# A change to a kernel

A Trainium2 kernel in Tile for eight cores. Each change is traced through the code before it is run; then its result is given, and at the end why.

## The inputs

From the reference program:

~~~python
kernel_name = 'mk_xattn_seq_d2_seqx_r4_074207'
~~~

The reference program's inputs, by name, type and shape, before any split over the cores:

~~~text
x: bfloat16 [2, 512, 1024]
ctx_4096: bfloat16 [2, 1024, 1024]
fside_BxSxS_0: bfloat16 [2, 512, 512]
L1_xattn_W1: bfloat16 [6, 6]
L1_xattn_g1: bfloat16 [6]
L1_xattn_b1: bfloat16 [6]
L1_xattn_W2: bfloat16 [3, 6]
L1_xattn_g2: bfloat16 [3]
L1_xattn_b2: bfloat16 [3]
L1_xattn_W3: bfloat16 [1, 3]
L1_xattn_g3: bfloat16 [1]
L1_xattn_b3: bfloat16 [1]
~~~

## The kernel

This version passes the check below.

~~~python
import functools
from concourse import bass, mybir
from concourse.libnrt import PhysicalAddress, get_dma_mask_from_physical, logical_to_physical_core_id
dt = mybir.dt
Alu = mybir.AluOpType
Act = mybir.ActivationFunctionType
AX = mybir.AxisListType
F32, BF, U16 = dt.float32, dt.bfloat16, dt.uint16
P = 128
BIG = float(2.0**100)
TINY = 1e-20
EPS = 1e-5
PI = 3.14159265358979
NTOT = 2 * 1024 * 30
def input_shard_spec():
    return {
        "ctx_4096": (("core_a",), None, None),
        "x": (("core_a",), None, ("core_b", "hbm")),
    }
@functools.cache
def _phys(node):
    return [logical_to_physical_core_id(lg, node, trn_type="TRN2") for lg in range(128)]
def _to(arm, sem, src, dst, j, engines=15, skip=0):
    ph = _phys(arm.node_id_4 & 1)
    lg = arm.logical % 128
    me, pd = ph[lg], ph[lg ^ j]
    free = get_dma_mask_from_physical(me, pd) & ~skip
    use = [e for e in range(16) if free >> e & 1]
    first = 2 * (lg % 8) % len(use)
    use = (use[first:] + use[:first])[:engines]
    assert len(use) == engines
    pa = PhysicalAddress.from_phys(pd)
    return bass.RemoteDMATransfer(
        dma_engine_mask=sum(1 << e for e in use),
        srcs=[bass.Src(src)],
        dsts=[bass.Dst(dst, rid=pa.rid, pnc=pa.pnc, write_sem=sem.sem)],
    )
POOL = [mybir.EngineType.Pool]
def to_rank0(tc, cc, sems, pieces, token, marks):
    for arm in tc.SwitchCoreId(POOL, n=256):
        r = arm.logical % 8
        if r == 0:
            continue
        for sem, piece, mark in zip(sems, pieces, marks):
            data = _to(arm, sem, piece[:, 0], piece[:, r], r, 2)
            cc.remote_dma_fused([data, _to(arm, sem, token, mark, 0, 14, data.dma_engine_mask)])
    for sem, piece, mark in zip(sems, pieces, marks):
        cc.wait_inc(sem, 14, acquire=[piece[:, 1:8], mark], expected_ns=3000)
ORD = (0, 2, 1, 3)
class Gather:
    def __init__(self, tc, cc, sems, full):
        self.tc, self.cc, self.sems, self.full = tc, cc, sems, full
    def _across(self, arm, h):
        f = self.full
        self.cc.remote_dma_fused([_to(arm, self.sems[h], f[:, h, 0], f[:, h, 1], 2)])
    def _pair(self, arm, h):
        f = self.full
        src, dst = (f[:, h, i : i + 2].rearrange("p a b -> p (a b)") for i in (0, 2))
        self.cc.remote_dma_fused([_to(arm, self.sems[2 + h], src, dst, 1)])
    def _wait(self, i, acquire):
        self.cc.wait_inc(self.sems[i], 15, acquire=[acquire], expected_ns=2000)
    def first(self):
        for arm in self.tc.SwitchCoreId(POOL, n=256):
            self._across(arm, 0)
        self._wait(0, self.full[:, 0, 1])
    def second(self):
        for arm in self.tc.SwitchCoreId(POOL, n=256):
            self._pair(arm, 0)
            self._across(arm, 1)
        self._wait(2, self.full[:, 0, 2:4].rearrange("p a b -> p (a b)"))
        self._wait(1, self.full[:, 1, 1])
    def third(self):
        for arm in self.tc.SwitchCoreId(POOL, n=256):
            self._pair(arm, 1)
        self._wait(3, self.full[:, 1, 2:4].rearrange("p a b -> p (a b)"))
def merge(*chains):
    cur = [[next(c), i, c] for i, c in enumerate(chains)]
    while cur:
        cur.sort(key=lambda e: e[:2])
        try:
            cur[0][0] = next(cur[0][2])
        except StopIteration:
            cur.pop(0)
def kernel(tc, ins, outs):
    nc = tc.nc
    x, ctx, fs, out = ins["x"], ins["ctx_4096"], ins["fside_BxSxS_0"], outs[0]
    V, S, G, T = nc.vector, nc.scalar, nc.gpsimd, nc.tensor
    with (
        tc.sbuf_pool(name="cst", bufs=1) as cp,
        tc.sbuf_pool(name="big", bufs=1) as bp,
        tc.sbuf_pool(name="big2", bufs=4) as bp2,
        tc.sbuf_pool(name="wrk", bufs=2) as wp,
        tc.psum_pool(name="psS", bufs=2) as ps2,
        tc.psum_pool(name="psq", bufs=2) as psq,
        tc.psum_pool(name="psw", bufs=2) as ps1,
    ):
        _n = [0]
        def ct(shape, d=F32, pool=cp):
            _n[0] += 1
            return pool.tile(shape, d, name=f"t{_n[0]}")
        def w(shape, d=F32):
            return ps1.tile(shape, d, name="w", tag="w")
        def wq(shape, d=F32):
            return psq.tile(shape, d, name="q", tag="q")
        pid = nc.sync.partition_id()
        b0 = pid % 2
        b1 = (pid // 2) % 2
        x_bf = ct([P, 4, 256], BF)
        w0 = ct([P, 4, 512], BF)
        w1 = ct([P, 4, 512], BF)
        prm_b = ct([P, 77], BF)
        cball = bp.tile([P, 4, 8, 256], BF, name="cball", tag="big")
        cb = [cball[:, j] for j in range(4)]
        for s in range(4):
            j0, j1 = ORD[s] & 1, ORD[s] >> 1
            off = 256 * (2 * (j1 + b1 * (1 - 2 * j1)) + j0 + b0 * (1 - 2 * j0))
            nc.sync.dma_start(out=cb[s], in_=ctx[0, :, bass.ds(off, 256)].rearrange("(k p) c -> p k c", p=P))
        nc.sync.dma_start(out=x_bf[:], in_=x[0].rearrange("(t p) c -> p t c", p=P))
        nc.sync.dma_start(out=w0[:], in_=fs[0].rearrange("(t p) c -> p t c", p=P))
        nc.sync.dma_start(out=w1[:], in_=fs[1].rearrange("(t p) c -> p t c", p=P))
        o = 0
        for nm, n in (("W1", 36), ("g1", 6), ("b1", 6), ("W2", 18), ("g2", 3), ("b2", 3), ("W3", 3), ("g3", 1), ("b3", 1)):
            t = ins["L1_xattn_" + nm]
            ap = t[:, :].flatten() if len(t.shape) == 2 else t[:]
            nc.sync.dma_start(out=prm_b[:, o : o + n], in_=ap.unsqueeze(0).broadcast_to([P, n]))
            o += n
        io = ct([P, P])
        G.iota(io[:], [[1, P]], base=0, channel_multiplier=0, allow_small_or_imprecise_dtypes=True)
        iob = ct([P, P], BF)
        G.iota(iob[:], [[1, P]], base=0, channel_multiplier=0, allow_small_or_imprecise_dtypes=True)
        pc = ct([P, 1])
        G.iota(pc[:], [[0, 1]], base=0, channel_multiplier=1, allow_small_or_imprecise_dtypes=True)
        nhalf = ct([P, P])
        G.memset(nhalf[:], -0.5)
        nhalfb = ct([P, P], BF)
        G.memset(nhalfb[:], -0.5)
        ones = ct([P, P])
        G.memset(ones[:], 1.0)
        ident = ct([P, P], BF)
        V.tensor_scalar(ident[:], io[:], pc[:, 0:1], None, op0=Alu.is_equal)
        J = ct([P, 64], BF)
        V.tensor_tensor(J[:], ident[:, 0:64], ident[:, 64:128], op=Alu.add)
        Jm = ct([P, 64], BF)
        V.tensor_copy(Jm[:], J[:])
        V.memset(Jm[:, 60:64], 0.0)
        identf = ct([64, 64])
        V.tensor_scalar(identf[:], io[0:64, 0:64], pc[0:64, 0:1], None, op0=Alu.is_equal)
        sphp = ct([P, 3, 64], BF)
        V.memset(sphp[:], 0.0)
        blk = ct([P, P])
        st3 = ct([P, 2])
        V.memset(st3[:], 0.0)
        hm = ct([P, 2])
        V.tensor_scalar(hm[:, 0:1], pc[:], 64.0, None, op0=Alu.is_lt)
        V.tensor_scalar(hm[:, 1:2], pc[:], 64.0, None, op0=Alu.is_ge)
        Jh = ct([P, 2, 64], BF)
        for h in range(2):
            V.tensor_scalar(Jh[:, h], J[:], hm[:, h : h + 1], None, op0=Alu.mult)
            V.tensor_scalar(blk[:, 64 * h : 64 * h + 64], ones[:, 0:64], hm[:, h : h + 1], 1.0 / NTOT, op0=Alu.mult, op1=Alu.mult)
        attx = ct([P, 2, 32], BF)
        G.memset(attx[:], 0.0)
        lox = ct([P, 4, 32], BF)
        G.memset(lox[:], 0.0)
        hix = ct([P, 4, 32], BF)
        G.memset(hix[:], 0.0)
        R = ct([P, 32, 64], BF)
        G.memset(R[:], 0.0)
        Y = [ct([P, 2, 4, 512], BF) for _ in range(5)]
        sta = [ct([P, 8, k]) for k in (6, 4, 2)]
        gath = ct([P, 4, 8, 256], BF)
        token = ct([P, 16], BF)
        G.memset(token[:], 0.0)
        marks = [ct([P, 16], BF) for _ in range(4)]
        with tc.collective(
            replica_groups=[list(range(8))],
            shared_outs=[t[:] for t in Y + sta + marks + [gath]],
            sems=27,
        ) as cc:
            Sp = [ps2.tile([P, 1024], F32, name="Sp", tag="S") for _ in range(2)]
            cen = ct([P, 2, 3])
            xtab = ct([P, 8, 3], BF)
            rl = ct([P, 4, 256], BF)
            prm = ct([P, 77])
            pW1 = prm[:, 0:36].rearrange("p (o i) -> p o i", o=6)
            pg1, pb1 = prm[:, 36:42], prm[:, 42:48]
            pW2 = prm[:, 48:66].rearrange("p (q o) -> p q o", q=3)
            pg2, pb2, pW3, pg3, pb3 = prm[:, 66:69], prm[:, 69:72], prm[:, 72:75], prm[:, 75:76], prm[:, 76:77]
            v = [[ct([P, 8]) for _ in range(4)] for _ in range(2)]
            idx = [ct([P, 32], U16) for _ in range(2)]
            mask = [ct([P, 1024], BF) for _ in range(2)]
            def warm(n):
                d = w([P, 4, 128])
                for _ in range(n):
                    T.matmul(d[:], iob[:], iob[:].unsqueeze(1).broadcast_to([P, 4, 128]), start=True, stop=True)
            def scores(j):
                for t in range(2):
                    o_ = Sp[t][:, j * 256 : (j + 1) * 256]
                    for k in range(8):
                        T.matmul(o_, cb[0][:, k, t * 128 : (t + 1) * 128], cb[j][:, k, :], start=(k == 0 and j % 2 == 0), stop=False)
            def norms(j, rows, stop=False):
                for t in range(2):
                    for i, s_ in enumerate(rows):
                        lh = nhalf if s_.dtype == F32 else nhalfb
                        T.matmul(Sp[t][:, j * 256 : (j + 1) * 256], lh[:], s_, start=False, stop=stop and i == len(rows) - 1)
            def split(s_):
                hi_, lo_ = ct([P, 256], BF), ct([P, 256], BF)
                S.copy(hi_[:], s_)
                G.tensor_tensor(lo_[:], s_, hi_[:], op=Alu.subtract)
                return [hi_[:], lo_[:]]
            def chain_s():
                yield 10.0
                warm(8)
                yield 13.0
                sq = [bp2.tile([P, 8, 256], F32, name="sq", tag="sq") for _ in range(4)]
                sqa = [ct([P, 256]) for _ in range(4)]
                S.activation(sq[0][:], cb[0], Act.Square)
                scores(0)
                n = 4
                while n:
                    G.tensor_tensor(sq[0][:, 0:n], sq[0][:, 0:n], sq[0][:, n : 2 * n], op=Alu.add)
                    n //= 2
                for j in (1, 2):
                    S.activation(sq[j][:], cb[j], Act.Square)
                    scores(j)
                    V.tensor_reduce(sqa[j][:], sq[j][:].rearrange("p k c -> p c k"), axis=AX.X, op=Alu.add)
                s3 = sq[3]
                scores(3)
                S.activation(s3[:, 0:4], cb[3][:, 0:4], Act.Square)
                s1 = split(sqa[1][:])
                s0 = split(sq[0][:, 0])
                S.activation(s3[:, 4:8], cb[3][:, 4:8], Act.Square)
                V.tensor_reduce(sqa[3][:], s3[:].rearrange("p k c -> p c k"), axis=AX.X, op=Alu.add)
                norms(1, s1)
                norms(0, s0, True)
                s2 = split(sqa[2][:])
                S.activation(rl[:, 0:2], x_bf[:, 0:2], Act.Relu, scale=99.0)
                G.tensor_tensor(rl[:, 0:2], rl[:, 0:2], x_bf[:, 0:2], op=Alu.add)
                S.activation(rl[:, 2:4], x_bf[:, 2:4], Act.Relu, scale=99.0)
                yield 23.0
                norms(2, s2)
                norms(3, [sqa[3][:]], True)
                yield 24.2
                for t in range(2):
                    sa = bp2.tile([P, 2, 1024], F32, name="Sa", tag="sq")
                    Sa.append([sa[:, i] for i in range(2)])
                for t in range(2):
                    V.max(v[t][0][:], Sp[t][:])
                    V.match_replace(Sa[t][0], v[t][0][:], Sp[t][:], -BIG)
                    yield 27.3 + 2.3 * t
                    S.activation(mask[t][:], Sa[t][0], Act.Relu, scale=-1.0 / BIG)
                for t in range(2):
                    V.max_index(idx[t][:, 0:8], v[t][0][:], Sp[t][:])
                yield 31.9
                xtp = w([P, 8, 3])
                for a in range(8):
                    T.matmul(xtp[:, a, :], cb[a // 2][0:3, 0, (a % 2) * 128 : (a % 2) * 128 + 128], ident[0:3, 0:3], start=True, stop=True)
                S.copy(xtab[:], xtp[:])
                S.copy(cen[:], xtp[:, 0:2, :])
            Sa = []
            lo_u = [ct([P, 32], U16) for _ in range(2)]
            hi_u = [ct([P, 32], U16) for _ in range(2)]
            lo = [ct([P, 32], BF) for _ in range(2)]
            hi = [ct([P, 32], BF) for _ in range(2)]
            xyz = ct([P, 3, 2, 30])
            def knock(t, r):
                if 1 <= r < 3:
                    V.match_replace(Sa[t][r % 2], v[t][r][:], Sa[t][(r - 1) % 2], -BIG)
            def passes(t, r):
                s0, n = r * 8, (8 if r < 3 else 6)
                if r:
                    src = Sa[t][(r - 1) % 2]
                    V.max(v[t][r][:], src)
                    V.max_index(idx[t][:, s0 : s0 + 8], v[t][r][:], src)
                knock(t, r)
                sl = slice(s0, s0 + n)
                V.tensor_scalar(lo_u[t][:, sl], idx[t][:, sl], 127, None, op0=Alu.bitwise_and)
                V.tensor_scalar(hi_u[t][:, sl], idx[t][:, sl], 7, None, op0=Alu.logical_shift_right)
                V.tensor_copy(lo[t][:, sl], lo_u[t][:, sl])
                V.tensor_copy(hi[t][:, sl], hi_u[t][:, sl])
            def fetch1(t, r):
                s0, n = r * 8, (8 if r < 3 else 6)
                lbp = ps2.tile([P, 8, P], F32, name="lbp", tag="S")
                for i in range(n):
                    T.matmul(lbp[:, i, :], lo[t][:, s0 + i : s0 + i + 1].broadcast_to([P, P]), ident[:], start=True, stop=True)
                lbs = wp.tile([P, 8, P], BF, name="lbs", bufs=3)
                S.copy(lbs[:, 0:n, :], lbp[:, 0:n, :])
                return lbs
            def fetch2(t, r, lbs):
                s0, n = r * 8, (8 if r < 3 else 6)
                sl = slice(s0, s0 + n)
                oh = wp.tile([P, 8, P], BF, name="oh")
                V.tensor_scalar(oh[:, 0:n, :], lbs[:, 0:n, :], pc[:, 0:1], None, op0=Alu.is_equal)
                vp = w([P, 8, 8, 3])
                for i in range(n):
                    T.matmul(vp[:, i], oh[:, i, :], xtab[:], start=True, stop=True)
                ah = wp.tile([P, 8, 8], F32, name="ah")
                V.tensor_tensor(
                    ah[:, 0:n, :],
                    hi[t][:, sl].unsqueeze(2).broadcast_to([P, n, 8]),
                    io[:, 0:8].unsqueeze(1).broadcast_to([P, n, 8]),
                    op=Alu.is_equal,
                )
                return vp, ah
            def fetch3(t, r, vp, ah):
                s0, n = r * 8, (8 if r < 3 else 6)
                sl = slice(s0, s0 + n)
                va = wp.tile([P, 3, 8, 8], F32, name="va")
                V.tensor_tensor(
                    va[:, :, 0:n, :],
                    vp[:, 0:n].rearrange("p s a c -> p c s a"),
                    ah[:, 0:n, :].unsqueeze(1).broadcast_to([P, 3, n, 8]),
                    op=Alu.mult,
                )
                V.tensor_reduce(xyz[:, :, t, sl], va[:, :, 0:n, :], axis=AX.X, op=Alu.add)
            def neighbours(t0):
                todo = [(t, r) for r in range(4) for t in range(2)]
                n = len(todo)
                st = []
                for i in range(n + 3):
                    if i < n:
                        passes(*todo[i])
                        st.append(fetch1(*todo[i]))
                        t0 += 0.35 if i < 2 else 3.75 if i < 6 else 2.6
                        yield t0
                    if 2 <= i < n + 2:
                        st[i - 2] = fetch2(*todo[i - 2], st[i - 2])
                        t0 += 0.55
                        yield t0
                    if i >= 3:
                        fetch3(*todo[i - 3], *st[i - 3])
                        t0 += 0.55
                        yield t0
            AttT = ct([P, 8, 256], BF)
            K1a = ct([P, 6, 64], BF)
            K1b = ct([64, 6, 64], BF)
            K2 = ct([P, 3, 4, 64], BF)
            K3 = ct([P, 2, 64], BF)
            g1c, b1c = ct([P, 3]), ct([P, 3])
            g2c, b2c = ct([P, 2]), ct([P, 2])
            def chain_k():
                yield 34.0
                G.tensor_copy(prm[:], prm_b[:])
                H = (slice(0, 64), slice(64, 128))
                sb = ct([P, 6])
                A = ct([P, 6, 3])
                G.tensor_tensor(sb[:], pW1[:, :, 3], pW1[:, :, 4], op=Alu.add)
                G.tensor_tensor(sb[:], sb[:], pW1[:, :, 5], op=Alu.add)
                G.tensor_scalar(sb[:], sb[:], 1.0 / 3.0, None, op0=Alu.mult)
                G.tensor_tensor(A[:], pW1[:, :, 0:3], pW1[:, :, 3:6], op=Alu.add)
                G.tensor_tensor(A[:], A[:], sb[:].unsqueeze(2).broadcast_to([P, 6, 3]), op=Alu.subtract)
                G.tensor_scalar(A[:, :, 1:3], A[:, :, 1:3], 2.0, None, op0=Alu.mult)
                Ac = ct([P, 6])
                w2c = ct([P, 3, 4])
                w3c = ct([P, 2])
                for t_ in (w2c, g2c, b2c, w3c):
                    G.memset(t_[:], 0.0)
                for h in range(2):
                    G.tensor_copy(Ac[H[h]], A[H[h], :, h])
                    G.tensor_copy(g1c[H[h]], pg1[H[h]].rearrange("p (t h) -> p h t", h=2)[:, h])
                    G.tensor_copy(b1c[H[h]], pb1[H[h]].rearrange("p (t h) -> p h t", h=2)[:, h])
                    G.tensor_copy(w2c[H[h], :, 0:3], pW2[H[h]].rearrange("p q (t h) -> p h t q", h=2)[:, h])
                    n2 = 2 - h
                    for c_, p_ in ((g2c, pg2), (b2c, pb2), (w3c, pW3)):
                        G.tensor_copy(c_[H[h], 0:n2], p_[H[h], h : h + 2 * n2 - 1 : 2])
                Jp, Jl = Jm[:].unsqueeze(1), Jm[0:64].unsqueeze(1)
                G.tensor_tensor(K1a[:], Jp.broadcast_to([P, 6, 64]), Ac[:].unsqueeze(2).broadcast_to([P, 6, 64]), op=Alu.mult)
                G.tensor_tensor(K1b[:], Jl.broadcast_to([64, 6, 64]), A[0:64, :, 2].unsqueeze(2).broadcast_to([64, 6, 64]), op=Alu.mult)
                w2v = w2c[:].rearrange("p t q -> p (t q)")
                G.tensor_tensor(
                    K2[:].rearrange("p t q s -> p (t q) s"), Jp.broadcast_to([P, 12, 64]), w2v.unsqueeze(2).broadcast_to([P, 12, 64]), op=Alu.mult
                )
                G.tensor_tensor(K3[:], Jp.broadcast_to([P, 2, 64]), w3c[:].unsqueeze(2).broadcast_to([P, 2, 64]), op=Alu.mult)
            hots = []
            TA = 31.3 + 30.0
            done = []
            def chain_a():
                t0 = 31.3
                yield t0
                for t0 in neighbours(t0):
                    yield t0
                done.append(t0)
                pre = ct([P, 1])
                S.activation(pre[:], ones[:, 0:1], Act.Sqrt)
                rel = ct([P, 3, 2, 30])
                V.tensor_tensor(rel[:], xyz[:], cen[:].rearrange("p t c -> p c t").unsqueeze(3).broadcast_to([P, 3, 2, 30]), op=Alu.subtract)
                rf = rel[:].rearrange("p c t s -> p c (t s)")
                X_, Y_, Z_ = rf[:, 0], rf[:, 1], rf[:, 2]
                xab = ct([P, 60])
                S.activation(xab[:], X_, Act.Abs)
                sq3 = ct([P, 3, 60])
                V.tensor_tensor(sq3[:], rf, rf, op=Alu.mult)
                neg = ct([P, 60])
                sgn = ct([P, 60])
                off = ct([P, 60])
                G.tensor_scalar(neg[:], X_, 0.0, None, op0=Alu.is_lt)
                G.tensor_scalar(off[:], Y_, 0.0, PI, op0=Alu.is_ge, op1=Alu.mult)
                G.tensor_scalar(sgn[:], neg[:], -2.0, 1.0, op0=Alu.mult, op1=Alu.add)
                G.tensor_scalar(off[:], off[:], 1.0, -PI / 2, op0=Alu.mult, op1=Alu.add)
                G.tensor_tensor(off[:], off[:], neg[:], op=Alu.mult)
                s2 = ct([P, 60])
                r2 = ct([P, 60])
                RT = ct([P, 3, 60])
                V.tensor_tensor(s2[:], sq3[:, 0], sq3[:, 1], op=Alu.add)
                V.tensor_tensor(r2[:], s2[:], sq3[:, 2], op=Alu.add)
                V.tensor_scalar(RT[:, 0], s2[:], TINY, None, op0=Alu.max)
                V.tensor_scalar(RT[:, 1], r2[:], TINY, None, op0=Alu.max)
                V.scalar_tensor_tensor(RT[:, 2], s2[:], TINY, sq3[:, 2], op0=Alu.max, op1=Alu.add)
                SQ = ct([P, 3, 60])
                S.activation(SQ[:], RT[:], Act.Sqrt)
                S.copy(sphp[:, 0, 0:60], SQ[:, 1])
                yield t0 + 2.2
                den = ct([P, 2, 60])
                V.tensor_tensor(den[:, 0], xab[:], SQ[:, 0], op=Alu.add)
                V.tensor_tensor(den[:, 1], SQ[:, 2], SQ[:, 0], op=Alu.add)
                rat = ct([P, 2, 60])
                rec = ct([P, 2, 60])
                V.reciprocal(rec[:], den[:])
                V.tensor_tensor(rat[:], rec[:], rf[:, 1:3], op=Alu.mult)
                at = ct([P, 2, 60])
                S.activation(at[:], rat[:], Act.Arctan)
                yield t0 + 4.4
                V.scalar_tensor_tensor(sphp[:, 1, 0:60], r2[:], TINY, at[:, 1], op0=Alu.is_ge, op1=Alu.mult)
                ph = ct([P, 60])
                V.tensor_tensor(ph[:], at[:, 0], sgn[:], op=Alu.mult)
                V.tensor_tensor(ph[:], ph[:], off[:], op=Alu.add)
                V.scalar_tensor_tensor(sphp[:, 2, 0:60], s2[:], TINY, ph[:], op0=Alu.is_ge, op1=Alu.mult)
                def all_reduce(st, buf, sem):
                    inc = cc.remote_dma_broadcast_einops(buf[:], st[:], remote_sem=sem, repeat="R p f -> S p R f")
                    cc.wait_inc(sem, inc if isinstance(inc, int) else 16, acquire=[buf[:]], expected_ns=2500)
                def sum_up(buf, k, tp):
                    rs = ct([P, k])
                    V.tensor_reduce(rs[:], buf[:].rearrange("p r k -> p k r"), axis=AX.X, op=Alu.add)
                    T.matmul(tp, blk[:], rs[:], start=True, stop=True)
                def affine(mv, g, b, n):
                    st = ct([P, 2 * n])
                    V.tensor_copy(st[:], mv)
                    m, e2 = st[:, 0:n], st[:, n : 2 * n]
                    mm = ct([P, n])
                    V.tensor_tensor(mm[:], m, m, op=Alu.mult)
                    var = ct([P, n])
                    V.tensor_tensor(var[:], e2, mm[:], op=Alu.subtract)
                    ve = ct([P, n])
                    V.tensor_scalar(ve[:], var[:], 0.0, EPS, op0=Alu.max, op1=Alu.add)
                    rs = ct([P, n])
                    if n == 1:
                        G.tensor_tensor(rs[:], ve[:], nhalf[:, 0:1], op=Alu.pow)
                    else:
                        sd = ct([P, n])
                        S.activation(sd[:], ve[:], Act.Sqrt)
                        V.reciprocal(rs[:], sd[:])
                    sc = ct([P, n])
                    V.tensor_tensor(sc[:], rs[:], g, op=Alu.mult)
                    mc = ct([P, n])
                    V.tensor_tensor(mc[:], m, sc[:], op=Alu.mult)
                    sh = ct([P, n])
                    V.tensor_tensor(sh[:], b, mc[:], op=Alu.subtract)
                    return sc, sh
                MA = ps2.tile([P, 1024], F32, name="MA", tag="S")
                MB = ps2.tile([P, 1024], F32, name="MB", tag="S")
                T.matmul(MA[:, 0:128], sphp[:, 0:2].rearrange("p c s -> p (c s)"), ident[:], start=True, stop=True)
                T.matmul(MA[0:64, 128:256], sphp[:, 2], ident[:], start=True, stop=True)
                spT = ct([P, 2, 128], BF)
                S.copy(spT[:, 0], MA[:, 0:128])
                V.tensor_copy(spT[0:64, 1], MA[0:64, 128:256])
                H1 = MA[:, 512:896].rearrange("p (t n) -> p t n", t=3)
                for ot in range(3):
                    T.matmul(H1[:, ot], K1a[:, 2 * ot : 2 * ot + 2].rearrange("p o s -> p (o s)"), spT[:, 0], start=True, stop=False)
                    T.matmul(H1[:, ot], K1b[:, 2 * ot : 2 * ot + 2].rearrange("p o s -> p (o s)"), spT[0:64, 1], start=False, stop=True)
                yield t0 + 6.6
                junk = ct([P, 3, 128], BF)
                st1 = ct([P, 6])
                V.tensor_reduce(st1[:, 0:3], H1, axis=AX.X, op=Alu.add)
                for ot in range(3):
                    S.activation(junk[:, ot], H1[:, ot], Act.Square, accum_out=st1[:, 3 + ot : 4 + ot])
                all_reduce(st1, sta[0], cc.sems[20])
                yield t0 + 8.6
                sum_up(sta[0], 6, MA[:, 256:262])
                sc1, sh1 = affine(MA[:, 256:262], g1c[:], b1c[:], 3)
                yield t0 + 10.6
                z1 = ct([P, 3, 128])
                u1 = ct([P, 3, 128], BF)
                H2 = MB[:, 0:256].rearrange("p (t n) -> p t n", t=2)
                for ot in range(3):
                    S.activation(z1[:, ot], H1[:, ot], Act.Identity, scale=sc1[:, ot : ot + 1], bias=sh1[:, ot : ot + 1])
                    V.scalar_tensor_tensor(u1[:, ot], z1[:, ot], 0.2, z1[:, ot], op0=Alu.mult, op1=Alu.max)
                for q in range(2):
                    for ot in range(3):
                        T.matmul(H2[:, q], K2[:, ot, 2 * q : 2 * q + 2].rearrange("p q s -> p (q s)"), u1[:, ot], start=(ot == 0), stop=(ot == 2))
                yield t0 + 12.0
                st2 = ct([P, 4])
                V.tensor_reduce(st2[:, 0:2], H2, axis=AX.X, op=Alu.add)
                for q in range(2):
                    S.activation(junk[:, q], H2[:, q], Act.Square, accum_out=st2[:, 2 + q : 3 + q])
                all_reduce(st2, sta[1], cc.sems[21])
                yield t0 + 14.8
                sum_up(sta[1], 4, MB[:, 256:260])
                sc2, sh2 = affine(MB[:, 256:260], g2c[:], b2c[:], 2)
                yield t0 + 16.6
                z2 = ct([P, 2, 128])
                u2 = ct([P, 2, 128], BF)
                H3 = MB[0:64, 512:640]
                for q in range(2):
                    S.activation(z2[:, q], H2[:, q], Act.Identity, scale=sc2[:, q : q + 1], bias=sh2[:, q : q + 1])
                    V.scalar_tensor_tensor(u2[:, q], z2[:, q], 0.2, z2[:, q], op0=Alu.mult, op1=Alu.max)
                for q in range(2):
                    T.matmul(H3, K3[:, q], u2[:, q], start=(q == 0), stop=(q == 1))
                yield t0 + 17.8
                V.tensor_reduce(st3[0:64, 0:1], H3, axis=AX.X, op=Alu.add)
                S.activation(junk[0:64, 0], H3, Act.Square, accum_out=st3[0:64, 1:2])
                all_reduce(st3, sta[2], cc.sems[22])
                yield t0 + 20.2
                sum_up(sta[2], 2, MB[:, 640:642])
                sc3, sh3 = affine(MB[:, 640:642], pg3, pb3, 1)
                yield t0 + 22.0
                warm(6)
                z3 = ct([64, 128])
                u3 = ct([64, 128])
                V.tensor_scalar(z3[:], H3, sc3[0:64, 0:1], sh3[0:64, 0:1], op0=Alu.mult, op1=Alu.add)
                V.scalar_tensor_tensor(u3[:], z3[:], 0.2, z3[:], op0=Alu.mult, op1=Alu.max)
                T.matmul(MB[:, 704:768], u3[:], identf[:], start=True, stop=True)
                lg = MB[:, 704:764].rearrange("p (t s) -> p t s", t=2)
                yield t0 + 22.8
                warm(5)
                nm = ct([P, 2])
                V.tensor_reduce(nm[:], lg, axis=AX.X, op=Alu.max, negate=True)
                ex = ct([P, 2, 30])
                zs = ct([P, 2])
                for t in range(2):
                    S.activation(ex[:, t], lg[:, t], Act.Exp, bias=nm[:, t : t + 1], accum_out=zs[:, t : t + 1])
                rz = ct([P, 2])
                V.reciprocal(rz[:], zs[:])
                yield t0 + 23.8
                for t in range(2):
                    V.tensor_scalar(attx[:, t, 0:30], ex[:, t], rz[:, t : t + 1], None, op0=Alu.mult)
                aTp = MA[:, 320:384]
                for r in range(4):
                    T.matmul(MA[32 * r : 32 * r + 32, 320:384], attx[:, r // 2], Jh[:, r % 2], start=True, stop=True)
                warm(4)
                aT = ct([P, 64], BF)
                S.copy(aT[:], aTp)
                yield t0 + 24.6
                ahT, BT = hots
                for r in range(4):
                    g = slice(32 * r, 32 * r + 32)
                    V.tensor_tensor(R[g, 8 * r : 8 * r + 8], ahT[g], aT[g].unsqueeze(1).broadcast_to([32, 8, 64]), op=Alu.mult)
                yield t0 + 26.0
                AttV = AttT[:].rearrange("p a (r n) -> p n r a", r=4)
                for q in range(4):
                    dp = w([P, 16, 4, 8])
                    for i in range(16):
                        n4 = q * 16 + i
                        T.matmul(dp[:, i], BT[:, n4, :], R[:, :, n4], start=True, stop=True)
                    for r in range(4):
                        (S.copy if r % 2 else V.tensor_copy)(AttV[:, q * 16 : q * 16 + 16, r], dp[:, :, r])
            fin = []
            def chain_c():
                tc0 = TA + 0.3
                yield tc0
                for t in range(2):
                    for h in range(2):
                        G.tensor_scalar(lox[:, 2 * t + h, 0:30], lo[t][:, 0:30], hm[:, h : h + 1], None, op0=Alu.mult)
                        G.tensor_scalar(hix[:, 2 * t + h, 0:30], hi[t][:, 0:30], hm[:, h : h + 1], None, op0=Alu.mult)
                yield tc0 + 3
                loT = ct([P, 64])
                hiT = ct([P, 64], BF)
                for s_, d_ in ((lox, loT), (hix, hiT)):
                    tp = w([P, 64])
                    T.matmul(tp[:], s_[:].rearrange("p r j -> p (r j)"), J[:], start=True, stop=True)
                    S.copy(d_[:], tp[:])
                yield tc0 + 4.6
                ahT = ct([P, 8, 64], BF)
                BT = bp.tile([P, 64, P], BF, name="BT", tag="big")
                hots.extend((ahT, BT))
                V.tensor_tensor(
                    ahT[:],
                    hiT[:].unsqueeze(1).broadcast_to([P, 8, 64]),
                    iob[:, 0:8].unsqueeze(2).broadcast_to([P, 8, 64]),
                    op=Alu.is_equal,
                )
                n4 = 0
                for at_, dve, pool in (
                    (5.5, 5, 1), (6.2, 0, 1), (6.8, 4, 1), (7.3, 8, 1), (8.7, 0, 1), (9.3, 3, 1), (10.0, 0, 2), (11.0, 0, 1),
                    (11.8, 4, 1), (12.7, 8, 1), (14.5, 0, 1), (15.2, 3, 1), (16.5, 0, 2), (18.4, 8, 3), (22.4, 3, 0), (23.0, 64, 0),
                ):
                    yield TA + at_
                    for eng, k in ((V, dve), (G, pool)):
                        for _ in range(k):
                            if n4 < 64:
                                eng.tensor_scalar(BT[:, n4], iob[:], loT[:, n4 : n4 + 1], None, op0=Alu.is_equal)
                                n4 += 1
            Wt = [ct([P, 4, 512], BF) for _ in range(2)]
            M = ct([P, 8, 256], BF)
            def turn(i, c0=0, c1=4):
                for c in range(c0, c1):
                    wps = wq([P, 512], BF)
                    for o4 in range(4):
                        T.transpose(wps[:, o4 * 128 : o4 * 128 + 128], (w0, w1)[i][:, o4, c * 128 : c * 128 + 128], ident[:])
                    S.copy(Wt[i][:, c, :], wps[:])
            def left(m, pts, rl, wt, dst):
                yp = wq([P, 512])
                for c in range(4):
                    if c >= 2:
                        T.matmul(yp[:], pts[:, c, m * 128 : m * 128 + 128], wt[:, c, :], start=False, stop=False)
                    T.matmul(yp[:], rl[:, c, m * 128 : m * 128 + 128], wt[:, c, :], start=(c == 0), stop=(c == 3))
                    if c == 1:
                        yield
                S.activation(dst[:, m, 0], yp[:], Act.Copy, scale=0.01 / 9.0)
                yield
            def all_of(g):
                for _ in g:
                    pass
            ga = [Gather(tc, cc, cc.sems[4 * i : 4 * i + 4], Y[i]) for i in range(5)]
            def chain_p():
                yield 22.9
                turn(0, 0, 2)
                yield 24.5
                turn(0, 2, 4)
                all_of(left(0, x_bf, rl, Wt[0], Y[0]))
                yield 28.0
                ga[0].first()
                all_of(left(1, x_bf, rl, Wt[0], Y[0]))
                turn(1)
                yield 30.0
                ga[0].second()
                yield 32.0
                ga[0].third()
            def chain_m():
                for t in range(2):
                    yield (27.9, 32.4)[t]
                    for q in range(2):
                        mp = w([P, 4, P])
                        for i in range(4):
                            k = q * 4 + i
                            T.matmul(mp[:, i, :], mask[t][:, k * 128 : k * 128 + 128], ident[:], start=True, stop=(k != t))
                            if k == t:
                                T.matmul(mp[:, i, :], ident[:], ident[:], start=False, stop=True)
                        S.copy(M[:, q * 4 : q * 4 + 4, t * 128 : t * 128 + 128], mp[:])
            def mix(q, o4, k, y, rhs, stop):
                T.matmul(
                    q[:, o4 % 2],
                    y[:, k % 2, k // 2, o4 * 128 : o4 * 128 + 128],
                    rhs[:, k, :],
                    start=False,
                    stop=stop,
                )
            def open_mix(pts, y, rhs, own=(0, 1)):
                qs = []
                for b in range(2):
                    q = wq([P, 2, 256])
                    for o4 in (2 * b, 2 * b + 1):
                        T.matmul(q[:, o4 % 2], ident[:], pts[:, o4, :], start=(o4 % 2 == 0), stop=False)
                        for k in own:
                            mix(q, o4, k, y, rhs, False)
                    qs.append(q)
                return qs
            def chain_b():
                pts = x_bf
                tb = 35.4
                for blk in range(4):
                    yield tb - 1.5
                    npts = ct([P, 4, 256], BF)
                    nrl = ct([P, 4, 256], BF) if blk < 3 else None
                    qs = open_mix(pts, Y[blk], M)
                    for o4 in range(4):
                        yield tb + 0.2 + 0.9 * o4
                        b, c = o4 // 2, slice(o4, o4 + 1)
                        for k in range(2, 8):
                            mix(qs[b], o4, k, Y[blk], M, o4 % 2 == 1 and k == 7)
                        if o4 % 2:
                            c = slice(2 * b, 2 * b + 2)
                            S.copy(npts[:, c], qs[b][:])
                            if blk < 3:
                                S.activation(nrl[:, c], qs[b][:], Act.Relu, scale=99.0)
                                if b == 0:
                                    G.tensor_tensor(nrl[:, c], nrl[:, c], npts[:, c], op=Alu.add)
                    pts = npts
                    if blk < 3:
                        yield tb + 4.6
                        for i, _ in enumerate(left(0, npts, nrl, Wt[1], Y[blk + 1])):
                            yield tb + 5.4 + i
                        g = left(1, npts, nrl, Wt[1], Y[blk + 1])
                        next(g)
                        yield tb + 7.4
                        ga[blk + 1].first()
                        all_of(g)
                        yield tb + 9.0
                        ga[blk + 1].second()
                        yield tb + 11.0
                        ga[blk + 1].third()
                    else:
                        for m in range(2):
                            yield tb + 4.6 + 0.3 * m
                            xp = wq([P, 512], BF)
                            for c in range(4):
                                T.transpose(xp[:, c * 128 : c * 128 + 128], npts[:, c, m * 128 : m * 128 + 128], ident[:])
                            S.copy(Y[4][:, m, 0], xp[:])
                        yield tb + 5.8
                        ga[4].first()
                        ga[4].second()
                        yield tb + 9.0
                        ga[4].third()
                    tb += 13.4
                fin.append(pts)
            fin = []
            with tc.manual_schedule():
                merge(chain_s(), chain_a(), chain_p(), chain_m(), chain_k(), chain_b(), chain_c())
            pts = fin[0]
            for o4 in range(4):
                q = wq([P, 2, 256])
                T.matmul(q[:, o4 % 2], ident[:], pts[:, o4, :], start=True, stop=False)
                for k in range(8):
                    mix(q, o4, k, Y[4], AttT, k == 7)
                S.copy(gath[:, o4, 0], q[:, o4 % 2])
            to_rank0(tc, cc, cc.sems[23:27], [gath[:, c] for c in range(4)], token[:], [m[:] for m in marks])
        with tc.If(pid == 0):
            for c in range(4):
                nc.sync.dma_start(out=out[:, c * 128 : c * 128 + 128, :].rearrange("b p (r n) -> p b r n", r=4), in_=gath[:, c].rearrange("p (b r) n -> p b r n", b=2))
~~~

## The check

Each version is built for the chip and then run in the instruction-level simulator with its race detector on. The run must end, and the outputs must be finite and agree with the reference within bounds. A version can fail by a data race, a semaphore race, a deadlock, NaN or inf, wrong values, a read of memory that it has not written, or a refusal by the build. The simulator fills memory that was never written with NaN and refuses most reads of bytes that still belong to an earlier tile. Tile gives a tile its slot at its first write; tiles of one tag take their slots in the order in which the code first writes them, while other ready work may be reordered; a deadlock over slots is found when the kernel is built.

## Change 1, to the kernel above

~~~diff
--- before.py
+++ after.py
@@ -148,8 +148,9 @@
         sphp = ct([P, 3, 64], BF)
         V.memset(sphp[:], 0.0)
         blk = ct([P, P])
-        st3 = ct([P, 2])
-        V.memset(st3[:], 0.0)
+        st3 = [ct([P, 1]) for _ in range(2)]
+        for t in st3:
+            V.memset(t[:], 0.0)
         hm = ct([P, 2])
         V.tensor_scalar(hm[:, 0:1], pc[:], 64.0, None, op0=Alu.is_lt)
         V.tensor_scalar(hm[:, 1:2], pc[:], 64.0, None, op0=Alu.is_ge)
@@ -166,7 +167,7 @@
         R = ct([P, 32, 64], BF)
         G.memset(R[:], 0.0)
         Y = [ct([P, 2, 4, 512], BF) for _ in range(5)]
-        sta = [ct([P, 8, k]) for k in (6, 4, 2)]
+        sta = [ct([P, 8, k]) for k in (3, 3, 2, 2, 1, 1)]
         gath = ct([P, 4, 8, 256], BF)
         token = ct([P, 16], BF)
         G.memset(token[:], 0.0)
@@ -174,7 +175,7 @@
         with tc.collective(
             replica_groups=[list(range(8))],
             shared_outs=[t[:] for t in Y + sta + marks + [gath]],
-            sems=27,
+            sems=30,
         ) as cc:
             Sp = [ps2.tile([P, 1024], F32, name="Sp", tag="S") for _ in range(2)]
             cen = ct([P, 2, 3])
@@ -246,7 +247,7 @@
                 for t in range(2):
                     V.max(v[t][0][:], Sp[t][:])
                     V.match_replace(Sa[t][0], v[t][0][:], Sp[t][:], -BIG)
-                    yield 27.3 + 2.3 * t
+                    yield 27.2 + 2.5 * t
                     S.activation(mask[t][:], Sa[t][0], Act.Relu, scale=-1.0 / BIG)
                 for t in range(2):
                     V.max_index(idx[t][:, 0:8], v[t][0][:], Sp[t][:])
@@ -371,14 +372,13 @@
                 )
                 G.tensor_tensor(K3[:], Jp.broadcast_to([P, 2, 64]), w3c[:].unsqueeze(2).broadcast_to([P, 2, 64]), op=Alu.mult)
             hots = []
-            TA = 31.3 + 30.0
-            done = []
+            TA = 64.2
             def chain_a():
                 t0 = 31.3
                 yield t0
                 for t0 in neighbours(t0):
                     yield t0
-                done.append(t0)
+                t0 = TA
                 pre = ct([P, 1])
                 S.activation(pre[:], ones[:, 0:1], Act.Sqrt)
                 rel = ct([P, 3, 2, 30])
@@ -424,21 +424,24 @@
                 V.tensor_tensor(ph[:], at[:, 0], sgn[:], op=Alu.mult)
                 V.tensor_tensor(ph[:], ph[:], off[:], op=Alu.add)
                 V.scalar_tensor_tensor(sphp[:, 2, 0:60], s2[:], TINY, ph[:], op0=Alu.is_ge, op1=Alu.mult)
-                def all_reduce(st, buf, sem):
-                    inc = cc.remote_dma_broadcast_einops(buf[:], st[:], remote_sem=sem, repeat="R p f -> S p R f")
-                    cc.wait_inc(sem, inc if isinstance(inc, int) else 16, acquire=[buf[:]], expected_ns=2500)
-                def sum_up(buf, k, tp):
-                    rs = ct([P, k])
-                    V.tensor_reduce(rs[:], buf[:].rearrange("p r k -> p k r"), axis=AX.X, op=Alu.add)
-                    T.matmul(tp, blk[:], rs[:], start=True, stop=True)
-                def affine(mv, g, b, n):
-                    st = ct([P, 2 * n])
-                    V.tensor_copy(st[:], mv)
-                    m, e2 = st[:, 0:n], st[:, n : 2 * n]
+                def all_reduce(st, i):
+                    for h in range(2):
+                        sem, buf = cc.sems[20 + 2 * i + h], sta[2 * i + h]
+                        inc = cc.remote_dma_broadcast_einops(buf[:], st[h][:], remote_sem=sem, repeat="R p f -> S p R f")
+                        cc.wait_inc(sem, inc if isinstance(inc, int) else 16, acquire=[buf[:]], expected_ns=2500)
+                def affine(i, n, mv, g, b):
+                    def mean(h):
+                        rs = ct([P, n])
+                        V.tensor_reduce(rs[:], sta[2 * i + h][:].rearrange("p r k -> p k r"), axis=AX.X, op=Alu.add)
+                        o_ = mv[:, h * n : h * n + n]
+                        T.matmul(o_, blk[:], rs[:], start=True, stop=True)
+                        return o_
+                    m = ct([P, n])
+                    V.tensor_copy(m[:], mean(0))
                     mm = ct([P, n])
-                    V.tensor_tensor(mm[:], m, m, op=Alu.mult)
+                    V.tensor_tensor(mm[:], m[:], m[:], op=Alu.mult)
                     var = ct([P, n])
-                    V.tensor_tensor(var[:], e2, mm[:], op=Alu.subtract)
+                    V.tensor_tensor(var[:], mean(1), mm[:], op=Alu.subtract)
                     ve = ct([P, n])
                     V.tensor_scalar(ve[:], var[:], 0.0, EPS, op0=Alu.max, op1=Alu.add)
                     rs = ct([P, n])
@@ -451,66 +454,67 @@
                     sc = ct([P, n])
                     V.tensor_tensor(sc[:], rs[:], g, op=Alu.mult)
                     mc = ct([P, n])
-                    V.tensor_tensor(mc[:], m, sc[:], op=Alu.mult)
+                    V.tensor_tensor(mc[:], m[:], sc[:], op=Alu.mult)
                     sh = ct([P, n])
                     V.tensor_tensor(sh[:], b, mc[:], op=Alu.subtract)
                     return sc, sh
                 MA = ps2.tile([P, 1024], F32, name="MA", tag="S")
                 MB = ps2.tile([P, 1024], F32, name="MB", tag="S")
                 T.matmul(MA[:, 0:128], sphp[:, 0:2].rearrange("p c s -> p (c s)"), ident[:], start=True, stop=True)
-                T.matmul(MA[0:64, 128:256], sphp[:, 2], ident[:], start=True, stop=True)
+                T.matmul(MB[0:64, 128:256], sphp[:, 2], ident[:], start=True, stop=True)
                 spT = ct([P, 2, 128], BF)
                 S.copy(spT[:, 0], MA[:, 0:128])
-                V.tensor_copy(spT[0:64, 1], MA[0:64, 128:256])
-                H1 = MA[:, 512:896].rearrange("p (t n) -> p t n", t=3)
+                V.tensor_copy(spT[0:64, 1], MB[0:64, 128:256])
+                S.activation(pre[:], ones[:, 0:1], Act.Sqrt)
+                H1 = [MA[:, 384:512], MA[:, 512:640], MA[:, 640:768]]
                 for ot in range(3):
-                    T.matmul(H1[:, ot], K1a[:, 2 * ot : 2 * ot + 2].rearrange("p o s -> p (o s)"), spT[:, 0], start=True, stop=False)
-                    T.matmul(H1[:, ot], K1b[:, 2 * ot : 2 * ot + 2].rearrange("p o s -> p (o s)"), spT[0:64, 1], start=False, stop=True)
+                    T.matmul(H1[ot], K1a[:, 2 * ot : 2 * ot + 2].rearrange("p o s -> p (o s)"), spT[:, 0], start=True, stop=False)
+                    T.matmul(H1[ot], K1b[:, 2 * ot : 2 * ot + 2].rearrange("p o s -> p (o s)"), spT[0:64, 1], start=False, stop=True)
                 yield t0 + 6.6
                 junk = ct([P, 3, 128], BF)
-                st1 = ct([P, 6])
-                V.tensor_reduce(st1[:, 0:3], H1, axis=AX.X, op=Alu.add)
-                for ot in range(3):
-                    S.activation(junk[:, ot], H1[:, ot], Act.Square, accum_out=st1[:, 3 + ot : 4 + ot])
-                all_reduce(st1, sta[0], cc.sems[20])
+                st1 = [ct([P, 3]) for _ in range(2)]
+                S.activation(junk[:, 0], H1[0], Act.Square, accum_out=st1[1][:, 0:1])
+                V.tensor_reduce(st1[0][:, 1:3], MA[:, 512:768].rearrange("p (t n) -> p t n", t=2), axis=AX.X, op=Alu.add)
+                V.tensor_reduce(st1[0][:, 0:1], H1[0], axis=AX.X, op=Alu.add)
+                for ot in (1, 2):
+                    S.activation(junk[:, ot], H1[ot], Act.Square, accum_out=st1[1][:, ot : ot + 1])
+                all_reduce(st1, 0)
                 yield t0 + 8.6
-                sum_up(sta[0], 6, MA[:, 256:262])
-                sc1, sh1 = affine(MA[:, 256:262], g1c[:], b1c[:], 3)
+                sc1, sh1 = affine(0, 3, MA[:, 256:262], g1c[:], b1c[:])
                 yield t0 + 10.6
                 z1 = ct([P, 3, 128])
                 u1 = ct([P, 3, 128], BF)
-                H2 = MB[:, 0:256].rearrange("p (t n) -> p t n", t=2)
+                H2 = [MB[:, 0:128], MB[:, 768:896]]
                 for ot in range(3):
-                    S.activation(z1[:, ot], H1[:, ot], Act.Identity, scale=sc1[:, ot : ot + 1], bias=sh1[:, ot : ot + 1])
+                    S.activation(z1[:, ot], H1[ot], Act.Identity, scale=sc1[:, ot : ot + 1], bias=sh1[:, ot : ot + 1])
                     V.scalar_tensor_tensor(u1[:, ot], z1[:, ot], 0.2, z1[:, ot], op0=Alu.mult, op1=Alu.max)
                 for q in range(2):
                     for ot in range(3):
-                        T.matmul(H2[:, q], K2[:, ot, 2 * q : 2 * q + 2].rearrange("p q s -> p (q s)"), u1[:, ot], start=(ot == 0), stop=(ot == 2))
+                        T.matmul(H2[q], K2[:, ot, 2 * q : 2 * q + 2].rearrange("p q s -> p (q s)"), u1[:, ot], start=(ot == 0), stop=(ot == 2))
                 yield t0 + 12.0
-                st2 = ct([P, 4])
-                V.tensor_reduce(st2[:, 0:2], H2, axis=AX.X, op=Alu.add)
+                st2 = [ct([P, 2]) for _ in range(2)]
                 for q in range(2):
-                    S.activation(junk[:, q], H2[:, q], Act.Square, accum_out=st2[:, 2 + q : 3 + q])
-                all_reduce(st2, sta[1], cc.sems[21])
+                    V.tensor_reduce(st2[0][:, q : q + 1], H2[q], axis=AX.X, op=Alu.add)
+                    S.activation(junk[:, q], H2[q], Act.Square, accum_out=st2[1][:, q : q + 1])
+                all_reduce(st2, 1)
                 yield t0 + 14.8
-                sum_up(sta[1], 4, MB[:, 256:260])
-                sc2, sh2 = affine(MB[:, 256:260], g2c[:], b2c[:], 2)
+                sc2, sh2 = affine(1, 2, MB[:, 256:260], g2c[:], b2c[:])
                 yield t0 + 16.6
                 z2 = ct([P, 2, 128])
                 u2 = ct([P, 2, 128], BF)
                 H3 = MB[0:64, 512:640]
                 for q in range(2):
-                    S.activation(z2[:, q], H2[:, q], Act.Identity, scale=sc2[:, q : q + 1], bias=sh2[:, q : q + 1])
+                    S.activation(z2[:, q], H2[q], Act.Identity, scale=sc2[:, q : q + 1], bias=sh2[:, q : q + 1])
                     V.scalar_tensor_tensor(u2[:, q], z2[:, q], 0.2, z2[:, q], op0=Alu.mult, op1=Alu.max)
                 for q in range(2):
                     T.matmul(H3, K3[:, q], u2[:, q], start=(q == 0), stop=(q == 1))
                 yield t0 + 17.8
-                V.tensor_reduce(st3[0:64, 0:1], H3, axis=AX.X, op=Alu.add)
-                S.activation(junk[0:64, 0], H3, Act.Square, accum_out=st3[0:64, 1:2])
-                all_reduce(st3, sta[2], cc.sems[22])
+                V.tensor_reduce(st3[0][0:64], H3, axis=AX.X, op=Alu.add)
+                S.activation(junk[0:64, 0], H3, Act.Square, accum_out=st3[1][0:64])
+                S.activation(pre[:], ones[:, 0:1], Act.Exp)
+                all_reduce(st3, 2)
                 yield t0 + 20.2
-                sum_up(sta[2], 2, MB[:, 640:642])
-                sc3, sh3 = affine(MB[:, 640:642], pg3, pb3, 1)
+                sc3, sh3 = affine(2, 1, MB[:, 640:642], pg3, pb3)
                 yield t0 + 22.0
                 warm(6)
                 z3 = ct([64, 128])
@@ -542,7 +546,8 @@
                 ahT, BT = hots
                 for r in range(4):
                     g = slice(32 * r, 32 * r + 32)
-                    V.tensor_tensor(R[g, 8 * r : 8 * r + 8], ahT[g], aT[g].unsqueeze(1).broadcast_to([32, 8, 64]), op=Alu.mult)
+                    (G if r == 0 else V).tensor_tensor(R[g, 8 * r : 8 * r + 8], ahT[g], aT[g].unsqueeze(1).broadcast_to([32, 8, 64]), op=Alu.mult)
+                warm(4)
                 yield t0 + 26.0
                 AttV = AttT[:].rearrange("p a (r n) -> p n r a", r=4)
                 for q in range(4):
@@ -550,8 +555,7 @@
                     for i in range(16):
                         n4 = q * 16 + i
                         T.matmul(dp[:, i], BT[:, n4, :], R[:, :, n4], start=True, stop=True)
-                    for r in range(4):
-                        (S.copy if r % 2 else V.tensor_copy)(AttV[:, q * 16 : q * 16 + 16, r], dp[:, :, r])
+                    (S.copy if q % 2 else V.tensor_copy)(AttV[:, q * 16 : q * 16 + 16], dp[:])
             fin = []
             def chain_c():
                 tc0 = TA + 0.3
@@ -592,7 +596,7 @@
             M = ct([P, 8, 256], BF)
             def turn(i, c0=0, c1=4):
                 for c in range(c0, c1):
-                    wps = wq([P, 512], BF)
+                    wps = (wq, w)[i]([P, 512], BF)
                     for o4 in range(4):
                         T.transpose(wps[:, o4 * 128 : o4 * 128 + 128], (w0, w1)[i][:, o4, c * 128 : c * 128 + 128], ident[:])
                     S.copy(Wt[i][:, c, :], wps[:])
@@ -619,14 +623,17 @@
                 yield 28.0
                 ga[0].first()
                 all_of(left(1, x_bf, rl, Wt[0], Y[0]))
-                turn(1)
                 yield 30.0
                 ga[0].second()
                 yield 32.0
                 ga[0].third()
+                yield 33.8
+                turn(1, 0, 2)
+                yield 36.0
+                turn(1, 2, 4)
             def chain_m():
                 for t in range(2):
-                    yield (27.9, 32.4)[t]
+                    yield (27.9, 30.3)[t]
                     for q in range(2):
                         mp = w([P, 4, P])
                         for i in range(4):
@@ -711,7 +718,7 @@
                 for k in range(8):
                     mix(q, o4, k, Y[4], AttT, k == 7)
                 S.copy(gath[:, o4, 0], q[:, o4 % 2])
-            to_rank0(tc, cc, cc.sems[23:27], [gath[:, c] for c in range(4)], token[:], [m[:] for m in marks])
+            to_rank0(tc, cc, cc.sems[26:30], [gath[:, c] for c in range(4)], token[:], [m[:] for m in marks])
         with tc.If(pid == 0):
             for c in range(4):
                 nc.sync.dma_start(out=out[:, c * 128 : c * 128 + 128, :].rearrange("b p (r n) -> p b r n", r=4), in_=gath[:, c].rearrange("p (b r) n -> p b r n", b=2))
~~~

### Trace

1. Hunks in order.
   - `st3` becomes two `[P,1]` tiles, both zeroed.
   - `sta` becomes six buffers of widths 3,3,2,2,1,1, and `sems` goes from 27 to 30.
   - The mask yields become 27.2 and 29.7.
   - `TA = 64.2`; `done` is dropped, and `t0 = TA` follows `neighbours`.
   - `all_reduce` sends two halves. `affine` absorbs `sum_up`.
   - `MA`/`MB` columns move: the third spherical channel to `MB[0:64,128:256]`, `H1` to MA columns 384:768, `H2` to MB 0:128 and 768:896.
   - Three `pre` activations now exist.
   - `R` for `r == 0` moves to Pool, with an extra `warm(4)`. The `AttV` copy becomes one per `q`.
   - `turn(1)` moves to 33.8 and 36.0, on tag "w". `chain_m` t=1 moves to 30.3.
   - `to_rank0` takes sems 26:30.

2. Semaphores. Gathers use `cc.sems[4 * i : 4 * i + 4]`, i=0..4, so 0..19. `20 + 2 * i + h` gives 20,21 / 22,23 / 24,25. `to_rank0` takes 26..29. The indices are distinct and within 30. Each all-reduce semaphore has one broadcast and one `wait_inc` per core. Could the second wait be met by the first broadcast's increments? No: `sem` differs per h.

3. Could the split all-reduce hang? Emission is send0, wait0, send1, wait1 on every core. send0 needs only `st[0]`, and send1 needs `st[1]`; neither needs a later result. Every core emits its send before the matching wait and in the same order, including around the gathers (ga[3] at 69.6, 71.2, 73.2; the first all-reduce at 70.8). No cycle forms.

4. Shapes and first writes of the statistics. `st1[0]`: columns 1:3 from one reduce over `MA[:, 512:768]` seen as two groups of 128, column 0 from `H1[0]`. `st1[1]`: columns 0, 1 and 2 by `accum_out`. `st2[0]` and `st2[1]`: column q for q=0,1. `st3[h][0:64]` is written and rows 64..127 were zeroed. All bytes sent are therefore defined. Buffers are `[P,8,n]` against `[P,n]`, as the einops string asks. `buf` is acquired before the reduce in `mean`.

5. `affine`. `mean(0)` is emitted before its copy because arguments are evaluated first; it writes `mv[:, 0:n]`, and `mean(1)` writes `mv[:, n:2n]`. For n=3 these are MA 256:259 and 259:262; for n=2, MB 256:258 and 258:260; for n=1, MB 640 and 641. The subtract reads one PSUM operand and SBUF `mm`, within the Trainium skill's one-PSUM-input limit on its PSUM page. The Pool `pow` for n=1 reads only SBUF. The inner `blk` is the kernel's `[P,P]` tile, since `chain_b` has its own local `blk`. The values equal mean and E[x²] as before.

6. PSUM groups. Can a `start=True` destroy an open sum? MA has banks 0:512 and 512:1024.
   - `H1[0]` is in bank 0 and its pair K1a/K1b is adjacent on PE. `H1[1]` and `H1[2]` are in bank 1, each pair closed before the next starts.
   - `mean` starts groups in MA bank 0 when `H1[0]` is complete. The Trainium skill's PSUM page says the flag clears bits, not data, so `H1[0]` is still readable by the Identity activation.
   - `H2[0]` (MB bank 0) finishes three matmuls before `H2[1]` (bank 1). `H3` at 512:640 starts after `H2[1]` is complete.
   - Columns: MB 128:256, 0:128, 256:260, 512:640, 640:642, 704:768 and 768:896 are disjoint. MA 0:128, 256:262, 320:384 and 384:768 are disjoint.
   - The ACT read of bank 0 beside the VectorE read of bank 1 touches different banks, and same-bank pairs of engines within a tile are serialized by Tile. No collision is left.

7. Trace order after the yield changes. `mask[0]` is emitted at 27.2 and `chain_m` reads it at 27.9. `mask[1]` is emitted at 29.7 and read at 30.3. `M` is complete at 30.3, and `open_mix` first reads it at 35.4−1.5 = 33.9. `Wt[1]` is completed at 36.0 and first read at 40.0 by `left`. None is read before it is written.

8. Neighbour clock: 31.3 + 0.7 + 4·3.75 + 2·2.6 + 16·0.55 = 61.0, then `t0 = 64.2`, so the next yield is 66.4 and time stays monotone. `chain_c` starts at 64.5, fills `hots` at 69.1, and its last row at 87.2 completes the 64 one-hots. `hots` is unpacked at 88.8 and BT is read at 90.2. BT takes the `big` slot after `cball`'s last reader at 31.9.

9. Tag "w" has two slots, and `vp` tiles stay live from `fetch2` to a later `fetch3`. Does the moved `turn(1)` meet both slots held?
   - `neighbours`: pass 0 at 31.3, pass 1 at 31.65, pass 2 at 32.0, fetch2(0) at 35.75, pass 3 at 36.3, fetch2(1) at 40.05, fetch3(0) at 40.6.
   - Middle trip: fetch2(2) at 44.9, fetch3(1) at 45.45. Two `vp` are live only in such 0.55 windows.
   - `turn(1,0,2)` at 33.8: `xtp` (31.9) and the `mp` tiles (30.3) already have their readers, so no slot is pinned.
   - `turn(1,2,4)` at 36.0: `vp` 0 holds one slot. c=2 takes the other, `S.copy` frees it, and c=3 needs that same slot again.
   This closes because Tile allocates slots from a free pool rather than by strict rotation. fetch2(1) at 40.05 then finds that slot free.

10. Tag "q": `open_mix` holds both slots from 33.9 until the copies at tb+1.1 = 36.5 and tb+2.9 = 38.3. A "q" allocation by `turn(1)` inside that span would have been stuck, but `(wq, w)[i]` with i=1 takes "w". `turn(0)` stays at 22.9 and 24.5. The extra `warm(4)` at 88.8 comes after the `chain_c` `tp` tiles (67.5) and before `dp` (90.2), so no slot stays pinned.

11. `AttV[:, q*16 : q*16+16]` is `[P,16,4,8]` with element steps 1, 64, 256, and `dp` is `[P,16,4,8]` contiguous. Order n, r, a agrees. Three free dims fit the 4-D operand layout of the Trainium skill's SBUF page. q = 0..3 covers all 64 n.

12. `R` r=0 on Pool: inputs `ahT[0:32]` and `aT[0:32]` are SBUF bf16, and the output is SBUF; GpSimd touches no PSUM. `R` was zeroed earlier by Pool on the same partitions, and Tile tracks the dependency into the PE read at 90.2. The last gather's Pool waits (emitted by 84.6) do not depend on `R`.

13. `pre` is a scratch written by ACT only, from `ones`; no reader exists. `sta` stays at 384 bytes in all, so space growth is small. PSUM remains 4+2+2 banks.

14. Weighing: no fault was found. The riskiest new access is the c=3 allocation of `turn(1,2,4)` while `vp` 0 is live; the immediate `S.copy(Wt[i][:, c, :], wps[:])` releasing the other slot closes it. A smaller uncertainty is the broadcast helper with a one-element row, whose body is not printed. The forecast is a pass.

Verdict before the run: it passes the check (chance of passing: 80 in 100).

### Result

The version passed the check.

## Why change 1 passed

A near version deadlocked:

~~~text
concourse.bass_interp.DeadlockException: Deadlock detected!
Tile q_1612 (needed by I-1613, InstMatmult from kernel.py::601) is waiting for a slot of tag 'q' (without tag= or offset=, a tile's tag is its name) of pool 'psq' (bufs=2); all of that tag's slots are held by q_1545, q_1552.
If the tiles on a line above must be live at the same time, raise bufs= for their tag or give some of them another tag.
Core 0, ins I-1614, InstMatmult from kernel.py::601 deadlocked waiting for instruction I-1613, InstMatmult from kernel.py::601 to start in instruction I-1614
[cut]
~~~

From that version to this one:

~~~diff
--- before.py
+++ after.py
@@ -597,5 +597,5 @@
             def turn(i, c0=0, c1=4):
                 for c in range(c0, c1):
-                    wps = wq([P, 512], BF)
+                    wps = (wq, w)[i]([P, 512], BF)
                     for o4 in range(4):
                         T.transpose(wps[:, o4 * 128 : o4 * 128 + 128], (w0, w1)[i][:, o4, c * 128 : c * 128 + 128], ident[:])
~~~

The place that could most easily break is the second part of `turn(1)`. The change moves it to `yield 36.0`, where `chain_p` asks for tiles while the sums that `open_mix` started are still open. At 33.9, `open_mix` takes both "q" slots (`psq`, bufs=2) for `qs`. Their last readers are the `S.copy(npts[:, c], qs[b][:])` and Relu emitted at 36.5 and 38.3, after the remaining `mix` matmuls. Under `tc.manual_schedule()` the `T.transpose` emitted at 36.0 stands ahead of those matmuls on TensorE. A "q" tile at that point would wait for a slot that ScalarE can free only after that later TensorE work.

The near version used `wq` there. Its message shows this: `q_1612`, needed by matmult I-1613, waits while `q_1545` and `q_1552` hold all of tag 'q'. The hunk below the message places line 601 at the `T.transpose` of `turn`. Of the calls of `turn`, only `turn(1, 2, 4)` comes while `qs` holds both slots, so `q_1612` is its tile and the holders are the two `qs` tiles of `open_mix`.

`wps = (wq, w)[i]([P, 512], BF)` sends i=1 to tag "w". There `vp` of `fetch2(0)` (35.75 to 40.6) holds one slot, while `S.copy(Wt[i][:, c, :], wps[:])` frees the other after each c.

The deciding rule comes from the code and the message: a tile must not need a slot whose release depends on work that stands later on the engine that waits for it. In the kernel before the change, `turn(1)` ran at 28.0, before `open_mix`, which protected its "q" tiles.

The trace in hindsight. The forecast was right. Step 10 decided it: both "q" slots are held from 33.9 to 36.5 and 38.3, and "w" avoids them. The near version's message confirms that part. Step 9 closed the "w" side, resting on slots coming from a free pool.

Step 8 is false in "its last row at 87.2 completes the 64 one-hots": the rows before it already total 46 + 18 = 64, so the (22.4, 3, 0) row at 86.6 completes them and the last adds none. On step 12's "The last gather's Pool waits": here `wait_inc` without `block_collective=True` itself runs nothing on Pool.

The pass settles the doubt about the one-element broadcast row for the simulator; no chip run is shown.

To carry over. When PE work that allocates a PSUM tile is moved in a manual schedule, list the tiles of that tag live at the new time, and, if they hold all its slots, check that at least one of them is released without work emitted later on the same engine.
